# A change to a kernel

A Trainium2 kernel in raw Bass. Each change is traced through the code before it is run; then its result is given, and at the end why.

## The inputs

From the reference program:

~~~python
kernel_name = 'mk_gnn_ffn_d1_gnn_r32_9a3ad0'
~~~

The reference program's inputs, by name, type and shape:

~~~text
x: float32 [10000, 512]
src: int32 [10000]
dst: int32 [10000]
L0_gnn_Ws: float32 [8, 512, 64]
L0_gnn_Wb: float32 [8, 64]
L0_gnn_a_w: float32 [8, 128]
L0_gnn_a_b: float32 [8]
L0_ffn_w_up: float32 [64, 512]
L0_ffn_w_down: float32 [512, 64]
~~~

## The kernel

This version passes the check below. Parts that the changes do not touch are left out, as marked.

~~~python
import itertools
from contextlib import ExitStack
import concourse.bass as bass
from concourse import mybir
ALU = mybir.AluOpType
ACT = mybir.ActivationFunctionType
AX = mybir.AxisListType
F32 = mybir.dt.float32
F32R = mybir.dt.float32r
BF16 = mybir.dt.bfloat16
I32 = mybir.dt.int32
P = 128
BIG = 1.0e30
FAR = 20000
# ... lines 15 to 22 left out
class Chain:
    def __init__(self, eng, sem):
        self.eng, self.sem, self.base, self.n = eng, sem, 0, 0
    def mark(self, ins):
        ins.then_inc(self.sem, 1)
        self.n += 1
        return self.base + self.n
    def need(self, mark):
        self.eng.wait_ge(self.sem, mark)
    def link(self, ins):
        self.need(self.mark(ins))
    def enter(self, turn, per):
        self.start, self.per = self.base + self.n, per
        self.base, self.n = turn * per + self.start, 0
    def leave(self, turns):
        assert self.n == self.per, f"a turn of the loop marks {self.n} results, not {self.per}"
        self.base, self.n = self.start + turns * self.per, 0
def build(nc, x, src, dst, Ws, Wb, a_w, a_b, w_up, w_down, out):
    N, D = x.shape
    H, _, DH = Ws.shape
# ... lines 43 to 45 left out
    ET = 80
    EP = E // ET
    GR = 4
    NG = ET // GR
# ... lines 50 to 52 left out
    NT = 80
    DEN = D + 4
    RUN = DEN + H
    RW = RUN + H
# ... lines 57 to 59 left out
    YS = 8
    FS = 4
    XS = 28
    XI = 8
    TB = 4
# ... lines 65 to 68 left out
    rows = nc.dram_tensor("edge_rows", (P * ET + P, RW), F32, kind="Internal").ap()
# ... lines 70 to 72 left out
    with ExitStack() as ctx:
        def sb(name, shape, dt=F32):
            return ctx.enter_context(nc.sbuf_tensor(name, shape, dt))
# ... lines 76 to 79 left out
        xt_ps = bank[0:4]
        proj_ps = bank[2:4]
        sc_ps = bank[4:6]
# ... lines 83 to 85 left out
        shift = sb("shift", [P, P])
        before = sb("before", [P, P])
# ... lines 88 to 102 left out
        zrow = sb("zrow", [P, RW])
        const_s = sb("const_s", [P, H])
        dst_i = sb("dst_i", [P, ET], I32)
        nxt_i = sb("nxt_i", [P, ET], I32)
        prv_i = sb("prv_i", [P, 1], I32)
        src_i = sb("src_i", [P, ET], I32)
        gather_i = sb("gather_i", [P, NG, 2, GR], I32)
        dst_f = sb("dst_f", [P, ET])
        edge_no = sb("edge_no", [P, ET], I32)
        iota = sb("iota", [P, P])
        neg_a = sb("neg_a", [P, ET])
        neg_b = sb("neg_b", [P, ET])
        onehot = sb("onehot", [P, GR, P + NB], BF16)
        counted = sb("counted", [P, NB])
        zero_row = sb("zero_row", [P, 2])
        off = sb("off", [P, 1])
        gcol = sb("gcol", [P, ET])
        gates = sb("gates", [P, NG, H, GR + 1])
        headeq = sb("headeq", [P, ET])
# ... lines 122 to 127 stand in the diff
        x_in = sb("x_in", [P, QS, 2, D])
        xThi = sb("xThi", [P, 2, C, GR * P], F32R)
        xTlo = sb("xTlo", [P, 2, C, GR * P], F32R)
        bn_all = sb("bn_all", [P, NG1, GR - 1, 6])
        xsum = sb("xsum", [P, NG1])
# ... lines 133 to 136 left out
        meanT = sb("meanT", [P, NT])
# ... lines 138 to 143 left out
        xg = sb("xg", [P, 2, GR, D])
        xg_more = sb("xg_more", [P, 4, D])
        sdst = sb("sdst", [P, TB, GR, H])
        ssrc = sb("ssrc", [P, TB, GR, SW])
        xn = sb("xn", [P, 2, D])
        score = sb("score", [P, 2, H, GR + 1])
        mrun = sb("mrun", [P, 2, H, GR + 1])
# ... lines 151 to 155 left out
        row = sb("row", [P, 2, GR, RW])
        mB = sb("mB", [P, H, P])
        dB = sb("dB", [P, 2, P])
        egate = sb("egate", [P, P])
        cmask = sb("cmask", [P, P])
        gm = sb("gm", [P, H])
        wq_in = sb("wq_in", [P, H])
        wq = sb("wq", [P, H])
        tailrow = sb("tailrow", [P, D + H])
        fixrow = sb("fixrow", [P, RW])
        mtot = sb("mtot", [P, H])
        ab_in = sb("ab_in", [P, 2, H])
        ab = sb("ab", [P, 2, H])
        cden = sb("cden", [P, H])
# ... lines 170 to 205 left out
        src_table_out = sem("src_table_out")
        dst_table_out = sem("dst_table_out")
        idx_ready = sem("idx_ready")
# ... lines 209 to 221 left out
        pool_gate = sem("pool_gate")
# ... lines 223 to 250 left out
        normed = sem("normed")
        scored = sem("scored")
        exped = sem("exped")
        t2_done = sem("t2_done")
# ... lines 255 to 258 left out
        group_done = sem("group_done")
        w_ready = sem("w_ready")
        rows_out = [sem(f"rows_out{i}") for i in range(2)]
        aux_ready = sem("aux_ready")
        aux_done = sem("aux_done")
        most_done = sem("most_done")
        mB_ready = sem("mB_ready")
        tern_ready = sem("tern_ready")
        cross_in = sem("cross_in")
        cross_exp = sem("cross_exp")
        fix_got = sem("fix_got")
        fix_ready = sem("fix_ready")
        fix_out = sem("fix_out")
        x_got4 = [sem(f"x_got4_{i}") for i in range(YS)]
        rg_got = [sem(f"rg_got{i}") for i in range(FS)]
# ... lines 274 to 292 left out
        rows_v = rows[0:P * ET, :].rearrange("(p t) w -> p t w", t=ET)
# ... lines 294 to 306 left out
        def y_pair(a):
            home = (x_in[:].rearrange("p q k d -> p (q k d)"), xg[:].rearrange("p b r d -> p (b r d)"),
                    row[:, 0, :, :].rearrange("p r w -> p (r w)"))[a // 3]
            return home[:, a % 3 * 2 * RW:(a % 3 + 1) * 2 * RW].rearrange("p (k w) -> p k w", k=2)
# ... lines 311 to 340 left out
        def heads(ap):
            return ap.rearrange("p (h d) -> p h d", h=H)
        def over(ap, n):
            return ap.unsqueeze(2).to_broadcast([P, H, n])
        @block.sync
        def _(sp):
            def load(tile, slot, got):
                pair = x_in[:, slot, :, :] if got is x_got1 else y_pair(slot)[:, :, 0:D]
                if isinstance(tile, int) and tile == NT - 2:
                    sp.dma_start(pair[:, 0, :], x[TAIL0:N, :]).then_inc(got[slot], 16)
                else:
                    sp.dma_start(pair, x_main[:, bass.ds(tile, 2), :]).then_inc(got[slot], 16)
            def refill1(q, slot):
# ... lines 354 to 356 left out
                load(2 * q, slot, x_got1)
            for q in range(2):
                load(2 * q, q, x_got1)
            sp.wait_ge(pads_set, 6)
            dst2 = dst.rearrange("(p t) -> p t", t=ET)
            sp.dma_start(dst_i[0:EP, :], dst2).then_inc(idx_in, 16)
            sp.dma_start(src_i[0:EP, :], src.rearrange("(p t) -> p t", t=ET)).then_inc(idx_in, 16)
            sp.dma_start(nxt_i[0:EP - 1, :], dst[1:1 + (EP - 1) * ET].rearrange("(p t) -> p t", t=ET)).then_inc(idx_in, 16)
            sp.dma_start(nxt_i[EP - 1:EP, 0:ET - 1], dst[1 + (EP - 1) * ET:E].rearrange("(p t) -> p t", p=1)).then_inc(idx_in, 16)
            sp.dma_start(prv_i[1:EP, :], dst2[0:EP - 1, ET - 1:ET], allow_slow_non_contiguous=True).then_inc(idx_in, 16)
# ... lines 367 to 370 left out
            sp.dma_start(abb[:], a_b.partition_broadcast(P)).then_inc(bias_in, 16)
            for q in range(2, QS):
                load(2 * q, q, x_got1)
            sp.dma_start(up_sb[:], w_up).then_inc(ffw_in, 16)
            sp.dma_start(dn_sb[:], w_down.rearrange("(c k) f -> k c f", k=P)).then_inc(ffw_in, 16)
# ... lines 376 to 381 stand in the diff
                sp.wait_ge(tables_ready, k + 1)
                sp.dma_start(tab[0:FULL * P, :].rearrange("(p j) w -> p j w", j=FULL), sbt[:, 0:FULL, :]).then_inc(done, 16)
                sp.dma_start(tab[FULL * P:N, :], sbt[P - TN:P, FULL, :]).then_inc(done, 16)
            def rows_store(G, b):
                sp.wait_ge(group_done, G + 1)
                sp.dma_start(rows_v[:, bass.ds(G * GR, GR), :], row[:, b, :, :]).then_inc(rows_out[b], 16)
            for b in range(2):
                rows_store(b, b)
            with sp.Fori(1, 5) as i:
                for b in range(2):
                    rows_store(2 * i + b, b)
# ... lines 393 to 416 stand in the diff
                sp.wait_ge(o_ready, q + 1)
                sp.dma_start(out_main[:, bass.ds(2 * q, 2), :], o_pair(b)).then_inc(o_out[b], 16)
            with sp.Fori(0, NQ // YS - 2) as i:
                for slot in range(YS):
                    store(YS * i + slot, slot % 2)
                    load(2 * (YS * i + YS + slot), slot, x_got4)
            for slot in range(YS):
                store(NQ - 2 * YS + slot, slot % 2)
                load(2 * (NQ - YS + slot), slot, x_got4)
            for q in range(NQ - YS, NQ - 1):
# ... lines 427 to 433 left out
        def _(gp):
            ch = Chain(gp, pool_chain)
            lim_nodes = gp.to_reg(N - 1)
            lim_rows = gp.to_reg(P * ET + P - 1)
            gp.memset(dst_i[:], FAR).then_inc(pads_set, 1)
            gp.memset(nxt_i[:], FAR + 1).then_inc(pads_set, 1)
            gp.memset(prv_i[:], -1).then_inc(pads_set, 1)
            gp.memset(src_i[:], 0).then_inc(pads_set, 1)
            gp.iota(zero_i[:], [[0, 1]], base=P * ET, channel_multiplier=1).then_inc(pads_set, 1)
            gp.memset(zrow[:], 0.0).then_inc(pads_set, 1)
            gp.iota(edge_no[:], [[1, ET]], base=0, channel_multiplier=ET).then_inc(consts_set, 1)
            gp.iota(iota_i, [[1, P]], base=0, channel_multiplier=0).then_inc(iota_ready, 1)
# ... lines 446 to 455 left out
            gp.dma_start(rows[P * ET:P * ET + P, :], zrow[:]).then_inc(fill_out, 16)
# ... lines 457 to 460 left out
            def gather_x(t):
                gp.indirect_dma_start(x_slot(t), None, x, bass.IndirectOffsetOnAxis(ap=gather_i[:, t // GR, 1, t % GR:t % GR + 1], axis=0),
                                      bounds_check=lim_nodes, oob_is_err=False).then_inc(x_got2[x_sem(t)[0]], 16)
            def gather_src(G, b):
                for r in range(GR):
                    gp.indirect_dma_start(ssrc[:, G % TB, r, :], None, src_table, bass.IndirectOffsetOnAxis(ap=gather_i[:, G, 1, r:r + 1], axis=0),
                                          bounds_check=lim_nodes, oob_is_err=False).then_inc(src_got[b][r > 0], 16)
            def gather_dst(G, b):
                for r in range(GR):
                    gp.indirect_dma_start(sdst[:, G % TB, r, :], None, dst_table, bass.IndirectOffsetOnAxis(ap=gather_i[:, G, 0, r:r + 1], axis=0),
                                          bounds_check=lim_nodes, oob_is_err=False).then_inc(dst_got[b], 16)
            gp.wait_ge(idx_ready, 1)
            gp.sem_inc(pool_gate, 1)
# ... lines 474 to 476 left out
            for c in range(C):
                w = Wsb[:, c, :, :].rearrange("p h d -> p (h d)")
                gp.tensor_tensor(w, w, vbuf[:, 0, :], ALU.add).then_inc(shifted, 1)
            gp.wait_ge(gcol_ready, 1)
            ch.link(gp.memset(gates[:], -BIG))
            gp.tensor_copy(gates[:, :, :, 1:GR + 1],
                           gcol[:].rearrange("p (g s) -> p g s", s=GR).unsqueeze(2).to_broadcast([P, NG, H, GR])).then_inc(gates_ready, 1)
# ... lines 484 to 487 left out
            for n, t in enumerate(early):
                gp.wait_ge(lo1_done, 8 + 5 * n // 2)
                gp.sem_inc(pool_gate, 1)
                gather_x(t)
            gp.wait_ge(Whi_ready, C)
            gp.tensor_tensor(Wlo[:], Wsb[:].rearrange("p c h d -> p c (h d)"), Whi[:].bitcast(F32), ALU.subtract).then_inc(Wlo_ready, 1)
            gp.wait_ge(Wlo_ready, 1)
            gp.sem_inc(pool_gate, 1)
            for t in range(16, 20):
                gather_x(t)
            for j in range(XI):
                gp.wait_ge(lo1_done, NT - XI + j + 1)
                if j % GR == GR - 1:
                    gp.wait_ge(sq1_done, NT - XI + j + 1)
                gp.wait_ge(x_got2[j], 16)
                gp.sem_inc(pool_gate, 1)
# ... lines 504 to 510 stand in the diff
                    gp.wait_ge(dst_table_out, 32)
                    gp.sem_inc(pool_gate, 1)
                gather_dst(b, b)
            for G in range(2, NG):
                b = G % 2
                wait(gp, scored, G - TB + 1)
                wait(gp, normed, (G - TB + 1) * GR)
# ... lines 518 to 520 left out
                gp.sem_inc(pool_gate, 1)
                gather_src(G, b)
                gather_dst(G, b)
                for t in range(XA + 22 * (G - 2) // 9, XA + 22 * (G - 1) // 9):
                    gp.wait_ge(normed, t - (XS if t >= XA + XS else XA) + 1)
                    if x_sem(t)[1] > 32:
                        gp.wait_ge(x_got2[x_sem(t)[0]], x_sem(t)[1] - 16)
                    gp.sem_inc(pool_gate, 1)
# ... lines 529 to 539 stand in the diff
            gp.wait_ge(last_ready, 1)
# ... lines 541 to 551 stand in the diff
                    gp.indirect_dma_start(y_pair(a)[:, k, :], None, rows, bass.IndirectOffsetOnAxis(ap=where, axis=0),
                                          compute_op=ALU.add, bounds_check=lim_rows, oob_is_err=True).then_inc(rg_got[q % FS], 16)
        @block.scalar
        def _(act):
            def high1(t, b, r):
                act.wait_ge(t1_done, t + 1)
                act.activation(xThi[:, b, :, r * P:(r + 1) * P], xt_ps[r].rearrange("p (c n) -> p c n", c=C),
                               ACT.Copy).then_inc(hi1_done, 1)
            def scores1(g, b):
                act.wait_ge(s1_done, g + 1)
                wait(act, back_done, g - 1)
                act.activation(s_sb[:, b, :], sc_ps[b][0:4 * H, :], ACT.Copy).then_inc(s1_copied, 1)
            def group1(g, b):
                more, last = not isinstance(g, int) or g + 1 < NG1, x_in[:, 2 * (1 - b) + 1, 1, :]
                def col(tab):
                    return tab[:, bass.ds(g + 1, 1)]
                if more:
                    for r in range(GR):
                        wait(act, s1_done, g)
                        high1(GR * (g + 1) + r, 1 - b, r)
                        if r == GR - 2:
                            act.activation(junk[:, 0, :], last, ACT.Identity, accum_out=col(xsum)).then_inc(sum1_done, 1)
                    act.wait_ge(sum1_done, g + 2)
                    act.activation(col(xneg), col(xsum), ACT.Copy, scale=-1.0 / D).then_inc(neg1_done, 1)
                if not isinstance(g, int) or g >= 0:
                    scores1(g, b)
                if more:
                    act.wait_ge(neg1_done, g + 2)
                    act.activation(junk[:, 1, :], last, ACT.Square, bias=col(xneg), accum_out=col(xsq)).then_inc(sq1_done, GR)
# ... lines 581 to 583 left out
            for c in range(C):
                group1(2 + c, c % 2)
                act.wait_ge(shifted, c + 1)
                act.activation(Whi[:, c, :], Wsb[:, c, :, :].rearrange("p h d -> p (h d)"), ACT.Copy).then_inc(Whi_ready, 1)
# ... lines 588 to 595 left out
            def norm_tile(t):
# ... lines 597 to 600 left out
                act.activation(xn[:, r % 2, :], x_slot(t), ACT.Identity, bias=ssrc[:, G % TB, r, H:H + 1],
                               scale=ssrc[:, G % TB, r, H + 1:H + 2]).then_inc(normed, 1)
            def high2(t):
                act.wait_ge(t2_done, t + 1)
                wait(act, mm_done, t - 1)
                act.activation(xThi[:, t % 2, :, 0:P], xt_ps[t % 2].rearrange("p (c n) -> p c n", c=C),
                               ACT.Copy).then_inc(hi2_done, 1)
            def exps(G):
                act.wait_ge(scored, G + 1)
                act.activation(wc[:, G % 2, :, :, 1:GR + 1], expin[:, G % 2, :, :, :], ACT.Exp).then_inc(exped, 1)
            def distances(t):
                if t % GR == 0:
                    wait(act, onehot_ready, t // GR)
                act.activation(apart[:, t % GR, 0:P], iota[:], ACT.Abs, bias=neg_a[:, t:t + 1]).then_inc(apart_done, 1)
                act.activation(apart[:, t % GR, P:P + NB], iota[:, 0:NB], ACT.Abs, bias=neg_b[:, t:t + 1]).then_inc(apart_done, 1)
# ... lines 616 to 619 left out
            def ternary_out():
                act.wait_ge(aux_done, 3)
                act.activation(upT[:].rearrange("p c f -> p (c f)"), misc_ps[0].bitcast(BF16)[:, 0:C * F], ACT.Copy).then_inc(tern_ready, 1)
                act.activation(dnT[:], misc_ps[1].bitcast(BF16)[0:F, 0:D], ACT.Copy).then_inc(tern_ready, 1)
            act.wait_ge(ab_ready, 1)
            for t in range(GR):
                distances(t)
# ... lines 627 to 635 stand in the diff
                    if t + 1 < ET:
                        norm_tile(t + 1)
                    if t == 0:
# ... lines 639 to 651 stand in the diff
            def step(s, m, i=None):
                def on(q):
                    return not isinstance(q, int) or 0 <= q < NQ
                q0, a0, q1, a1, q2 = s, m % YS, s - 1, (m - 1) % YS, s - HLAG
                if on(q1):
                    act.wait_ge(qs_ready, q1 + 1)
                    for k in range(2):
                        act.activation(qm_tile(a1 % 2, k), yc_tile(a1 % 2, k), ACT.Copy, bias=MAGIC,
                                       scale=qv[:, a1, QSC, k:k + 1]).then_inc(qm_ready[k], 1)
                if on(q0):
                    act.wait_ge(rg_got[a0 % FS], 32 * behind(s, 0, FS, i, m) + 32)
                    for k in range(2):
                        ins = act.activation(sq_tile(k), y_pair(a0)[:, k, 0:D], ACT.Square, bias=y_pair(a0)[:, k, D:D + 1],
# ... lines 665 to 668 left out
                if on(q1):
                    act.wait_ge(qt_ready, 2 * q1 + 2)
                    wait(act, up_done, q1)
                    act.activation(qT[:], bank_pair[0][:], ACT.Copy, bias=-MAGIC).then_inc(qt_copied, 1)
                if on(q2):
                    act.wait_ge(ht_ready, q2 + 1)
                    wait(act, dn_done, q2 - 1)
                    act.activation(hqT[:, m % 2, :], ht_ps[0:F, 0:2 * P], ACT.Copy, bias=-MAGIC).then_inc(ht_copied, 1)
# ... lines 677 to 691 left out
        def _(pe):
# ... lines 693 to 723 left out
            pe.wait_ge(idx_ready, 1)
# ... lines 725 to 741 left out
            pe.wait_ge(aux_ready, 1)
            for k in range(2):
                mm = pe.matmul(misc_ps[0][:, k * P:(k + 1) * P], dB[:, k, :], identF[:], start=True, stop=True)
            mm.then_inc(aux_done, 1)
            pe.matmul(misc_ps[1][:, 0:1], inv_d[0:F, :], asum[0:F, 0:1], start=True, stop=True)
            pe.matmul(misc_ps[1][:, 1:2], inv_d[:], asum[:, 1:2], start=True, stop=True).then_inc(aux_done, 1)
            def turn2(t, r):
                pe.wait_ge(normed, t + 1)
# ... lines 750 to 753 left out
            def count(G, first, final):
                pe.wait_ge(onehot_ready, G + 1)
                for r in range(GR):
                    mm = pe.matmul(counts, onehot[:, r, 0:P], onehot[:, r, P:P + NB],
                                   start=(first and r == 0), stop=(final and r == GR - 1))
                mm.then_inc(counts_done if final else onehot_used, 1)
# ... lines 760 to 771 left out
            def ternary():
                pe.wait_ge(aux_ready, 2)
# ... lines 774 to 777 left out
                mm.then_inc(aux_done, 1)
            pe.wait_ge(Wlo_ready, 1)
            turn2(0, 0)
            for t in range(GR):
                turn2(t + 1, (t + 1) % GR)
                project(t, t)
                if t == 1:
                    ternary()
# ... lines 786 to 792 stand in the diff
                    project(t, r)
                    if r == 0:
                        count(i, False, False)
            def early_cross():
                pe.wait_ge(mB_ready, 1)
# ... lines 798 to 817 stand in the diff
                def on(q):
                    return not isinstance(q, int) or 0 <= q < NQ
                q1, b1, q2, b2 = s - 1, (m - 1) % 2, s - HLAG, (m - HLAG) % 2
                if on(q1):
                    wait(pe, qt_copied, q1)
# ... lines 823 to 847 left out
            for s in range(YS):
                step(s, s)
            with pe.Fori(1, NQ // YS) as i:
                for m in range(YS):
                    step(YS * i + m, m)
            for s in range(NQ, NQ + OLAG):
                step(s, s % YS)
        @block.vector
        def _(ve):
            ch = Chain(ve, dve_chain)
            ve.memset(inv_d[:], 1.0 / D)
            ve.memset(epsT[:], LN_EPS)
            ve.memset(magicN[:], -MAGIC)
            ve.memset(mrun[:], 0.0)
            ve.memset(den[:], 0.0)
# ... lines 863 to 868 stand in the diff
                    ve.wait_ge(x_got1[slot], loads)
                if r < GR - 1:
                    ve.bn_stats(bn_all[:, bass.ds(g, 1), r, :].rearrange("p o s -> p (o s)"), x_in[:, slot, r % 2, :]).then_inc(stats_done, 1)
                ve.wait_ge(hi1_done, t + 1)
                view = (slice(None), b, slice(None), slice(r * P, (r + 1) * P))
                ve.tensor_tensor(xTlo[view], xt_ps[r].rearrange("p (c n) -> p c n", c=C), xThi[view].bitcast(F32),
                                 ALU.subtract).then_inc(lo1_done, 1)
            def keep1(g, b):
                ve.wait_ge(back_done, g + 1)
                ve.tensor_copy(raw_s[:, bass.ds(GR * g, GR), :].rearrange("p t s -> p (t s)"),
                               misc_ps[b][:, 0:GR * 2 * H]).then_inc(kept, 1)
            def group1(g, b, loads):
                for r in range(GR):
                    if not isinstance(g, int) or g + 1 < NG1:
                        wait(ve, s1_done, g)
                        tile1(g + 1, GR * (g + 1) + r, 1 - b, r, 2 * (1 - b) + r // 2, loads)
                if not isinstance(g, int) or 0 < g:
# ... lines 886 to 893 left out
            ve.sem_inc(idx_ready, 1)
            ch.mark(ve.memset(gcol[:, 0:1], -BIG))
            ch.link(ve.tensor_tensor(gcol[:, 1:ET], dst_f[:, 1:ET], dst_f[:, 0:ET - 1], ALU.is_equal))
            ve.tensor_scalar(gcol[:, 1:ET], gcol[:, 1:ET], 1.0, BIG, ALU.subtract, ALU.mult).then_inc(gcol_ready, 1)
# ... lines 898 to 911 left out
            ve.sem_inc(wsum_ready, 1)
# ... lines 913 to 922 left out
            ve.tensor_tensor(wparts[:, :, 2 * H:4 * H], wts[:], wparts[:, :, 0:2 * H].bitcast(F32),
                             ALU.subtract).then_inc(wts_ready, 1)
            ve.wait_ge(Wmean_ready, 1)
            ve.scalar_tensor_tensor(vbuf[:, 0, :], wbb[:], 1.0 / D, misc_ps[1], ALU.mult, ALU.subtract).then_inc(shift_ready, 1)
# ... lines 927 to 943 left out
            ve.scalar_tensor_tensor(v_all[by_dve], v_all[by_dve], 1.0 / D, d_all[by_dve], ALU.mult, ALU.add).then_inc(var_ready, 1)
# ... lines 945 to 955 left out
            ch.mark(ve.tensor_scalar(src_tab[:, :, H], src_tab[:, :, H], 1.0, None, ALU.add))
# ... lines 957 to 959 left out
            ve.tensor_tensor(dst_tab[:], dst_tab[:], const_s[:].unsqueeze(1).to_broadcast([P, NT, H]), ALU.add).then_inc(tables_ready, 1)
            ve.wait_ge(iota_ready, 1)
            ch.mark(ve.tensor_copy(iota[:], iota_i))
            ch.mark(ve.memset(ones, 1.0))
            ch.mark(ve.tensor_copy(zero_row[:, 0:1], zero_i[:]))
            ch.link(ve.tensor_scalar(neg_a[:], dst_f[:], 0.5, 1.0 / FULL, ALU.add, ALU.mult))
            ch.link(ve.tensor_scalar(neg_a[:], neg_a[:], 0.5, MAGIC, ALU.subtract, ALU.add))
            ch.link(ve.tensor_scalar(neg_a[:], neg_a[:], MAGIC, float(P - 1), ALU.subtract, ALU.min))
            ch.link(ve.scalar_tensor_tensor(neg_b[:], neg_a[:], float(FULL), dst_f[:], ALU.mult, ALU.subtract))
            ch.mark(ve.tensor_scalar(zero_row[:, 1:2], zero_row[:, 0:1], 1.0, None, ALU.add))
            ch.link(ve.tensor_scalar(neg_a[:], neg_a[:], -1.0, None, ALU.mult))
            ve.sem_inc(ab_ready, 1)
            first, last = dst_f[:, 0:1], dst_f[:, ET - 1:ET]
            ch.link(ve.tensor_scalar(headeq[:], dst_f[:], first, 0.0, ALU.is_equal, ALU.add, accum_out=headcnt[:]))
            ch.mark(ve.tensor_copy(fx[:, 0:1], edge_no[:, 0:1]))
            ch.mark(ve.tensor_tensor(fx[:, 1:2], prv_i[:], dst_i[:, 0:1], ALU.is_equal))
            ch.mark(ve.tensor_tensor(fx[:, 2:3], nxt_i[:, ET - 1:ET], dst_i[:, 0:1], ALU.not_equal))
            ch.link(ve.tensor_scalar(fx[:, 3:4], headcnt[:], ET - 0.5, None, ALU.is_lt))
            ch.link(ve.tensor_tensor(fx[:, 4:5], fx[:, 2:3], fx[:, 3:4], ALU.max))
# ... lines 979 to 985 stand in the diff
            ch.mark(ve.tensor_reduce(asum[0:F, 0:1], up_sb[:], AX.X, ALU.add, apply_absolute_value=True))
            ch.link(ve.tensor_reduce(asum[:, 1:2], dn_sb[:].rearrange("p c f -> p (c f)"), AX.X, ALU.add, apply_absolute_value=True))
            ve.sem_inc(aux_ready, 1)
            ve.wait_ge(aux_done, 1)
            ch.link(ve.tensor_scalar(egate[:], misc_ps[0][:, 0:P], last, 1.0, ALU.is_equal, ALU.subtract))
            ch.mark(ve.tensor_scalar(egate[:], egate[:], BIG, None, ALU.mult))
            ch.mark(ve.scalar_tensor_tensor(cmask[:], misc_ps[0][:, P:2 * P], last, before[:], ALU.is_equal, ALU.mult))
            def low2(t, r):
# ... lines 994 to 996 left out
                ve.tensor_tensor(xTlo[view], xt_ps[r % 2].rearrange("p (c n) -> p c n", c=C), xThi[view].bitcast(F32),
                                 ALU.subtract).then_inc(lo2_done, 1)
            def scores(G, turn, b, q):
                gate = gates[:, bass.ds(G, 1), :, :].rearrange("p o h s -> p (o h) s")
                s = score[:, b, :, 1:GR + 1]
                m = mrun[:, b, :, :]
                ve.wait_ge(src_got[b][0], 16 * turn + 16)
                ve.wait_ge(src_got[b][1], 16 * (GR - 1) * turn + 16 * (GR - 1))
                ve.wait_ge(dst_got[b], 16 * GR * turn + 16 * GR)
                ch.mark(ve.tensor_copy(score[:, b, :, 0], mrun[:, 1 - b, :, GR]))
                mark = ch.mark(ve.tensor_tensor(s, sdst[:, q, :, :].rearrange("p s h -> p h s"),
                                                ssrc[:, q, :, 0:H].rearrange("p s h -> p h s"), ALU.add))
                yield
                ch.need(mark)
                mark = ch.mark(ve.scalar_tensor_tensor(s, s, 0.2, s, ALU.mult, ALU.max))
                yield
                ch.need(mark)
                mark = ch.mark(ve.tensor_tensor_scan(m.rearrange("p h s -> p (h s)"), gate.rearrange("p h s -> p (h s)"),
                                                     score[:, b, :, :].rearrange("p h s -> p (h s)"), 0.0, ALU.add, ALU.max))
                yield
                ch.need(mark)
                ch.mark(ve.tensor_tensor(expin[:, b, 0, :, :], s, m[:, :, 1:GR + 1], ALU.subtract))
                mark = ch.mark(ve.tensor_tensor(expin[:, b, 1, :, :], m[:, :, 0:GR], gate[:, :, 1:GR + 1], ALU.add))
                yield
                ch.need(mark)
                ve.tensor_tensor(expin[:, b, 1, :, :], expin[:, b, 1, :, :], m[:, :, 1:GR + 1], ALU.subtract).then_inc(scored, 1)
                yield
            def weights(G, turn, b):
# ... lines 1025 to 1038 left out
                ve.tensor_tensor(both, both, rd[:, b, :, :].unsqueeze(1).to_broadcast([P, 2, H, GR]), ALU.mult).then_inc(w_ready, 1)
                yield
                wait(ve, rows_out[b], 16 * turn)
# ... lines 1042 to 1044 left out
            def fold(t, b, r, small, last):
                prev = row[:, b, r - 1, 0:D] if r > 0 else row[:, 1 - b, GR - 1, 0:D]
                if r >= GR - 2 and last:
                    ve.wait_ge(most_done, r - GR + 3)
                elif r > 0:
                    ch.need(fold.mark)
                ch.mark(ve.tensor_tensor(heads(carry[:, r % 2, :]), heads(prev), over(wc[:, b, 1, :, r + 1], DH), ALU.mult))
                next(small, None)
                ve.wait_ge(mm_done, t + 1)
                ve.tensor_tensor(heads(vbuf[:, r % 2, :]), heads(proj_ps[r % 2]), over(wc[:, b, 0, :, r + 1], DH), ALU.mult).then_inc(v_done, 1)
                if not last or r < GR - 2:
                    low2(t + 2, r)
                else:
                    next(small, None)
                next(small, None)
                ve.wait_ge(v_done, t + 1)
                fold.mark = ch.mark(ve.scalar_tensor_tensor(row[:, b, r, 0:D], carry[:, r % 2, :], 1.0, vbuf[:, r % 2, :],
                                                            ALU.mult, ALU.add, accum_out=rowsum[:, b, r:r + 1]))
                def means(lo):
                    ch.need(fold.mark)
                    return ve.tensor_scalar(row[:, b, lo:r + 1, D], rowsum[:, b, lo:r + 1], -1.0 / D, None, ALU.mult)
                if r == GR - 1:
                    means(r if last else 0).then_inc(group_done, 1)
                elif r >= GR - 3 and last:
                    means(0 if r == GR - 3 else r).then_inc(most_done, 1)
                else:
                    next(small, None)
            mlast, dlast = mrun[:, 1, :, GR], den[:, 1, :, GR]
            def early_cross():
                yield
                ve.wait_ge(aux_done, 4)
                for k in range(2):
                    v = mB[:, 4 * k:4 * k + 4, :]
                    mark = ch.mark(ve.tensor_tensor(v, sc_ps[k].rearrange("p (h q) -> p h q", h=4),
                                                    egate[:].unsqueeze(1).to_broadcast([P, 4, P]), ALU.add))
                    yield
                    ch.need(mark)
                    mark = ch.mark(ve.tensor_reduce(gm[:, 4 * k:4 * k + 4], v, AX.X, ALU.max))
                    yield
                ch.need(mark)
                ve.tensor_tensor(wq_in[:], mlast, gm[:], ALU.subtract).then_inc(cross_in, 1)
                yield
            def early_last():
                ve.wait_ge(counts_done, 1)
                ve.tensor_tensor_scan(counted[:], ones, counts, 0.0, ALU.mult, ALU.add).then_inc(counted_ready, 1)
                yield
                ve.wait_ge(off_done, 1)
                mark = ch.mark(ve.tensor_tensor(off[:], off_ps, zero_row[:, 1:2], ALU.subtract))
                yield
                ch.need(mark)
                mark = ch.mark(ve.tensor_scalar(counted[:], counted[:], off[:], None, ALU.add))
                yield
                ch.need(mark)
                mark = ch.mark(ve.scalar_tensor_tensor(counted[:], counts, 0.5, counted[:], ALU.is_gt, ALU.mult))
                yield
# ... lines 1100 to 1119 stand in the diff
            ch.mark(ve.tensor_scalar(whalf[:, 0, :], wsc[:], 0.5, None, ALU.mult))
            ch.mark(ve.tensor_scalar(qsc[:], wsc[:], 1.0 / QMAX, None, ALU.mult))
            ch.link(ve.tensor_scalar(whalf[:, 1, :], wsc[:], -0.5, None, ALU.mult))
            ch.link(ve.tensor_scalar(tern[0:F, :], up_sb[:], whalf[0:F, 1, 0:1], None, ALU.is_lt))
            ch.link(ve.scalar_tensor_tensor(up_t[:], up_sb[:], whalf[0:F, 0, 0:1], tern[0:F, :], ALU.is_gt, ALU.subtract))
            dn2, dt2 = dn_sb[:].rearrange("p c f -> p (c f)"), dn_t[:].rearrange("p c f -> p (c f)")
            ch.link(ve.tensor_scalar(tern[:, 0:C * F], dn2, whalf[:, 1, 1:2], None, ALU.is_lt))
            ch.link(ve.scalar_tensor_tensor(dt2, dn2, whalf[:, 0, 1:2], tern[:, 0:C * F], ALU.is_gt, ALU.subtract))
            ve.sem_inc(aux_ready, 1)
            ve.wait_ge(gates_ready, 1)
            for part in (scores(0, 0, 0, 0), weights(0, 0, 0)):
                for _ in part:
                    pass
            ch.need(ch.base + ch.n)
            low2(1, 1)
            group(0, 0, 0, 0)
            group(1, 0, 1, 1)
            with ve.Fori(1, NG // TB) as i:
                ch.enter(i - 1, 20 * TB)
                for k in range(TB):
# ... lines 1140 to 1168 stand in the diff
            ve.sem_inc(fix_ready, 1)
            def step(s, m, i=None):
                def on(q):
                    return not isinstance(q, int) or 0 <= q < NQ
                def val(a, k):
                    return qv[:, a, k, :]
                q0, q2, q3 = s, s - HLAG, s - OLAG
                a0, a2, a3 = m % YS, (m - HLAG) % YS, (m - OLAG) % YS
                y0 = y_pair(a0)
                h1, h2 = hid2[:, 0, :, :], hid2[:, 1, :, :]
                mk = {}
                if on(q0):
                    ve.wait_ge(rg_got[a0 % FS], 32 * behind(s, 0, FS, i, m) + 32)
                    wait(ve, qm_ready[1], q0 - 1)
                    for k in range(2):
                        ins = ve.tensor_scalar(yc_tile(a0 % 2, k), y0[:, k, 0:D], y0[:, k, D:D + 1], None, ALU.add)
                    ins.then_inc(y_ready, 1)
                if on(q2):
                    ve.wait_ge(relu_ready, q2 + 1)
                    ve.tensor_scalar(h1, hid[:], QMAX, MAGIC, ALU.min, ALU.add).then_inc(h1_ready, 1)
# ... lines 1189 to 1245 left out
~~~

## The check

Each version is built for the chip and then run in the instruction-level simulator with its race detector on. The run must end, and the outputs must be finite and agree with the reference within bounds. A version can fail by a data race, a semaphore race, a deadlock, NaN or inf, wrong values, a read of memory that it has not written, or a refusal by the build. The simulator fills memory that was never written with NaN and refuses most reads of bytes that still belong to an earlier tile.

## Change 1, to the kernel above

~~~diff
--- before.py
+++ after.py
@@ -122,6 +122,9 @@
         headcnt = sb("headcnt", [P, 1])
         fx = sb("fx", [P, 8])
         fix_idx = sb("fix_idx", [P, 1], I32)
+        fix_early = sb("fix_early", [P, 1], I32)
+        in_last = sb("in_last", [P, GR])
+        fixstat = sb("fixstat", [P, 2 * H])
         zero_i = sb("zero_i", [P, 1], I32)
         last_sb = sb("last_sb", [P, NB], I32)
         last_end = sb("last_end", [P, 2], I32)
@@ -376,6 +379,8 @@
             with sp.Fori(1, NQ // QS - 1) as i:
                 for slot in range(QS):
                     refill1(QS * i + slot, slot)
+            sp.wait_ge(idx_ready, 1)
+            sp.dma_start(rows_v[:, ET - GR:ET, :], row[:, 1, GR - 1, :].unsqueeze(1).to_broadcast([P, GR, RW])).then_inc(src_table_out, 16)
             for slot in range(QS):
                 refill1(NQ - QS + slot, slot)
             for k, (tab, sbt, done) in enumerate(((src_table, src_tab, src_table_out), (dst_table, dst_tab, dst_table_out))):
@@ -393,24 +398,26 @@
             sp.wait_ge(normed, XA)
             for q in range(3):
                 load(2 * q, q, x_got4)
-            with sp.Fori(5, NG // 2 - 1) as i:
+            with sp.Fori(5, NG // 2 - 2) as i:
                 for b in range(2):
                     rows_store(2 * i + b, b)
+            rows_store(NG - 4, 0)
+            rows_store(NG - 3, 1)
+            sp.wait_ge(normed, ET - 2 * GR)
+            for q in range(3, 6):
+                load(2 * q, q, x_got4)
             rows_store(NG - 2, 0)
             sp.wait_ge(most_done, 1)
             sp.dma_start(rows_v[:, ET - GR:ET - 2, :], row[:, 1, 0:GR - 2, :]).then_inc(rows_out[1], 16)
+            sp.wait_ge(rows_out[0], 16 * (NG // 2))
+            for q in range(6, YS):
+                load(2 * q, q, x_got4)
             sp.wait_ge(most_done, 2)
             sp.dma_start(rows_v[:, ET - 2, :], row[:, 1, GR - 2, :]).then_inc(rows_out[1], 16)
             sp.wait_ge(group_done, NG)
             sp.dma_start(rows_v[:, ET - 1, :], row[:, 1, GR - 1, :]).then_inc(rows_out[1], 16)
             sp.wait_ge(last_ready, 1)
             sp.dma_start(last_tail.rearrange("n o -> o n"), last_sb[P - 1:P, FULL:NB]).then_inc(tail_put, 16)
-            for q in range(3, YS):
-                if q == 3:
-                    sp.wait_ge(normed, ET)
-                if q == 6:
-                    sp.wait_ge(rows_out[0], 16 * (NG // 2))
-                load(2 * q, q, x_got4)
             sp.wait_ge(tail_put, 16)
             sp.dma_start(last_end[P - TN:P, 0:1], last_tail).then_inc(tail_in, 16)
             def store(q, b):
@@ -504,7 +511,7 @@
                 gather_x(XS + j)
             for b in range(2):
                 if b == 0:
-                    gp.wait_ge(src_table_out, 32)
+                    gp.wait_ge(src_table_out, 48)
                     gp.sem_inc(pool_gate, 1)
                 gather_src(b, b)
                 if b == 0:
@@ -529,11 +536,18 @@
                     gather_x(t)
             ch.link(gp.memset(fixrow[:], 0.0))
             gp.wait_ge(rows_out[0], 16 * (NG // 2))
+            gp.wait_ge(rows_out[1], 16 * (NG // 2 - 1))
+            gp.sem_inc(pool_gate, 1)
+            gp.indirect_dma_start(fixrow[:], None, rows, bass.IndirectOffsetOnAxis(ap=fix_early[:], axis=0),
+                                  bounds_check=lim_rows, oob_is_err=False).then_inc(fix_got, 16)
+            def means(q):
+                a = q % YS
+                gp.wait_ge(x_got4[a], 16 * (q // YS) + 16)
+                return gp.tensor_scalar(y_pair(a)[:, :, D], meanT[:, 2 * q:2 * q + 2], -0.5, None, ALU.mult)
+            for q in range(FS):
+                ch.link(means(q))
+            gp.wait_ge(fix_ready, 1)
             gp.wait_ge(rows_out[1], 16 * (NG // 2 - 1) + 16 * 3)
-            gp.sem_inc(pool_gate, 1)
-            gp.indirect_dma_start(fixrow[:], None, rows, bass.IndirectOffsetOnAxis(ap=fix_idx[:], axis=0),
-                                  bounds_check=lim_rows, oob_is_err=False).then_inc(fix_got, 16)
-            gp.wait_ge(fix_ready, 1)
             gp.sem_inc(pool_gate, 1)
             gp.indirect_dma_start(rows, bass.IndirectOffsetOnAxis(ap=fix_idx[:], axis=0), fixrow[:], None,
                                   bounds_check=lim_rows, oob_is_err=False).then_inc(fix_out, 16)
@@ -541,11 +555,11 @@
             gp.wait_ge(fix_out, 16)
             for q in range(NQ):
                 a = q % YS
-                gp.wait_ge(x_got4[a], 16 * (q // YS) + 16)
                 wait(gp, y_ready, q - FS + 1)
                 if q == NQ - 1:
                     gp.wait_ge(tail_in, 16)
-                ch.link(gp.tensor_scalar(y_pair(a)[:, :, D], meanT[:, 2 * q:2 * q + 2], -0.5, None, ALU.mult))
+                if q >= FS:
+                    ch.link(means(q))
                 gp.sem_inc(pool_gate, 1)
                 for k in range(2):
                     where = last_sb[:, 2 * q + k:2 * q + k + 1] if q < NQ - 1 else last_end[:, k:k + 1]
@@ -627,9 +641,6 @@
             onehots(0)
             norm_tile(0)
             for G in range(NG):
-                if G == NG - 1:
-                    act.wait_ge(scored, NG)
-                    act.activation(mB[:], over(mrun[:, 1, :, GR], P), ACT.Copy).then_inc(mB_ready, 1)
                 for r in range(GR):
                     t = G * GR + r
                     high2(t)
@@ -639,13 +650,17 @@
                         exps(0)
                     if t == 2:
                         ternary_out()
+                    if t == GR * (NG - 1) - 1:
+                        act.wait_ge(scored, NG)
+                        act.activation(mB[:], over(mrun[:, 1, :, GR], P), ACT.Copy).then_inc(mB_ready, 1)
                     if G < NG - 1:
                         distances(t + GR)
+                    elif r == 1:
+                        act.wait_ge(cross_in, 1)
+                        act.activation(wq[:], wq_in[:], ACT.Exp).then_inc(cross_exp, 1)
                 if G < NG - 1:
                     exps(G + 1)
                     onehots(G + 1)
-            act.wait_ge(cross_in, 1)
-            act.activation(wq[:], wq_in[:], ACT.Exp).then_inc(cross_exp, 1)
             act.wait_ge(cross_in, 2)
             act.activation(ab[:], ab_in[:], ACT.Exp).then_inc(cross_exp, 1)
             act.activation(warm[:, 1:2], epsT[:], ACT.Sqrt)
@@ -786,7 +801,7 @@
                 if t == 3:
                     pe.wait_ge(tern_ready, 2)
                     count(0, True, False)
-            with pe.Fori(1, NG - 1) as i:
+            with pe.Fori(1, NG - 2) as i:
                 for r in range(GR):
                     t = GR * i + r
                     turn2(t + 1, (r + 1) % GR)
@@ -798,20 +813,24 @@
                 for h in range(H):
                     mm = pe.transpose(sc_ps[h // 4][:, (h % 4) * P:(h % 4 + 1) * P], mB[:, h, :], identF[:])
                 mm.then_inc(aux_done, 1)
-            for t in range(GR * (NG - 1), ET):
+            for t in range(GR * (NG - 2), ET):
                 if t + 1 < ET:
                     turn2(t + 1, (t + 1) % GR)
                 project(t, t % GR)
+                if t == GR * (NG - 2):
+                    count(NG - 2, False, False)
+                if t == GR * (NG - 1) - 1:
+                    early_cross()
                 if t == GR * (NG - 1):
                     count(NG - 1, False, True)
-                    early_cross()
                 if t == GR * (NG - 1) + 1:
                     pe.wait_ge(counted_ready, 1)
                     pe.matmul(off_ps, before[:], counted[:, NB - 1:NB], start=True, stop=True).then_inc(off_done, 1)
-            pe.wait_ge(aux_ready, 3)
-            pe.matmul(xt_ps[0], cmask[:], tailrow[:, 0:D], start=True, stop=True)
-            pe.matmul(sc_ps[0][:, 0:H], cmask[:], tailrow[:, D:D + H], start=True, stop=True)
-            pe.matmul(sc_ps[0][:, H:2 * H], shift[:], gm[:], start=True, stop=True).then_inc(aux_done, 1)
+                    pe.wait_ge(aux_ready, 3)
+                    pe.matmul(sc_ps[0][:, 0:H], cmask[:], tailrow[:, D:D + H], start=True, stop=True)
+                    pe.matmul(sc_ps[0][:, H:2 * H], shift[:], gm[:], start=True, stop=True).then_inc(aux_done, 1)
+            pe.wait_ge(aux_ready, 4)
+            pe.matmul(xt_ps[0], cmask[:], tailrow[:, 0:D], start=True, stop=True).then_inc(aux_done, 1)
             pe.wait_ge(fix_ready, 1)
             pe.wait_ge(tern_ready, 2)
             def step(s, m):
@@ -863,6 +882,7 @@
             ve.memset(wc[:], 0.0)
             ve.memset(hq[:], 0.0)
             ve.memset(row[:, :, :, D:DEN], 0.0)
+            ve.memset(row[:, 1, GR - 1, DEN:RW], 0.0)
             ch.mark(ve.memset(row[:, 1, GR - 1, 0:D], 0.0))
             def tile1(g, t, b, r, slot, loads):
                 if r % 2 == 0:
@@ -979,7 +999,11 @@
             ch.link(ve.tensor_tensor(fx[:, 5:6], fx[:, 4:5], fx[:, 1:2], ALU.mult))
             ch.link(ve.tensor_scalar(fx[:, 5:6], fx[:, 5:6], 1.0, -float(FAR), ALU.subtract, ALU.mult))
             ch.link(ve.tensor_tensor(fx[:, 6:7], fx[:, 0:1], headcnt[:], ALU.add))
+            ch.mark(ve.tensor_scalar(fx[:, 7:8], headcnt[:], ET - GR + 0.5, float(FAR), ALU.is_gt, ALU.mult))
             ch.link(ve.scalar_tensor_tensor(fix_idx[:], fx[:, 6:7], 1.0, fx[:, 5:6], ALU.subtract, ALU.add))
+            ch.mark(ve.tensor_tensor(in_last[:], headcnt[:].to_broadcast([P, GR]), iota[:, ET - GR + 1:ET + 1], ALU.is_equal))
+            ch.link(ve.tensor_tensor(fx[:, 6:7], fx[:, 6:7], fx[:, 7:8], ALU.add))
+            ch.mark(ve.scalar_tensor_tensor(fix_early[:], fx[:, 6:7], 1.0, fx[:, 5:6], ALU.subtract, ALU.add))
             ch.mark(ve.tensor_copy(dB[:, 0, :], last.to_broadcast([P, P])))
             ch.mark(ve.tensor_copy(dB[:, 1, :], first.to_broadcast([P, P])))
             ve.wait_ge(ffw_in, 32)
@@ -1100,20 +1124,71 @@
                 ch.need(mark)
                 ve.tensor_scalar(last_sb[:], counted[:], zero_row[:, 0:1], None, ALU.add).then_inc(last_ready, 1)
                 yield
-            def group(G, turn, b, q, last=False):
-                small = itertools.chain(early_last(), early_cross()) if last else scores(G + 1, turn + b, 1 - b, (q + 1) % TB)
+            def group(G, turn, b, q):
+                small = scores(G + 1, turn + b, 1 - b, (q + 1) % TB)
                 for r in range(GR):
-                    if r == 2 and not last:
+                    if r == 2:
                         for _ in small:
                             pass
                         small = weights(G + 1, turn + b, 1 - b)
                     if r == 0:
                         ve.wait_ge(w_ready, G + 1)
                         wait(ve, group_done, G)
-                    plain = (r == 2 and not last) or (r == 0 and isinstance(G, int) and G == 0)
-                    fold(G * GR + r, b, r, iter(()) if plain else small, last)
+                    plain = r == 2 or (r == 0 and isinstance(G, int) and G == 0)
+                    fold(G * GR + r, b, r, iter(()) if plain else small, False)
                 for _ in small:
                     pass
+            fa, fden, fmax = heads(fixrow[:, 0:D]), fixstat[:, 0:H], fixstat[:, H:2 * H]
+            def add_last(r):
+                ch.link(ve.scalar_tensor_tensor(fixrow[:, 0:D], row[:, 1, r, 0:D], in_last[:, r:r + 1], fixrow[:, 0:D],
+                                                ALU.mult, ALU.add))
+            def cross_weight():
+                yield
+                ve.wait_ge(cross_exp, 1)
+                ch.mark(ve.tensor_tensor(tailrow[:, D:D + H], dlast, wq[:], ALU.mult))
+                ch.need(ch.base + ch.n)
+                ve.sem_inc(aux_ready, 1)
+                yield
+            def fix_stats():
+                ve.wait_ge(fix_got, 16)
+                ch.link(ve.scalar_tensor_tensor(fixstat[:], row[:, 1, 0, DEN:RW], in_last[:, 0:1], fixrow[:, DEN:RW], ALU.mult, ALU.add))
+                for r in range(1, GR):
+                    ch.link(ve.scalar_tensor_tensor(fixstat[:], row[:, 1, r, DEN:RW], in_last[:, r:r + 1], fixstat[:], ALU.mult, ALU.add))
+            def cross_gain():
+                gmax = sc_ps[0][:, H:2 * H]
+                ve.wait_ge(aux_done, 5)
+                ch.link(ve.tensor_tensor(mtot[:], fmax, gmax, ALU.max))
+                ch.mark(ve.tensor_tensor(ab_in[:, 0, :], fmax, mtot[:], ALU.subtract))
+                ve.tensor_tensor(ab_in[:, 1, :], gmax, mtot[:], ALU.subtract).then_inc(cross_in, 1)
+                add_last(0)
+                ve.wait_ge(cross_exp, 2)
+                ch.mark(ve.tensor_tensor(fden, fden, ab[:, 0, :], ALU.mult))
+                ch.link(ve.tensor_tensor(cden[:], sc_ps[0][:, 0:H], ab[:, 1, :], ALU.mult))
+                ch.link(ve.tensor_tensor(cden[:], cden[:], fden, ALU.add))
+                ch.link(ve.tensor_scalar(cden[:], cden[:], 0.5, None, ALU.max))
+                ch.link(ve.reciprocal(cden[:], cden[:]))
+                ch.mark(ve.tensor_tensor(ab[:, 0, :], fden, cden[:], ALU.mult))
+                ch.link(ve.tensor_tensor(ab[:, 1, :], ab[:, 1, :], cden[:], ALU.mult))
+            def last_group():
+                G, small = NG - 1, cross_weight()
+                for _ in early_cross():
+                    pass
+                ve.wait_ge(w_ready, NG)
+                ve.wait_ge(group_done, G)
+                fold(GR * G, 1, 0, small, True)
+                for _ in small:
+                    pass
+                last = early_last()
+                next(last)
+                fold(GR * G + 1, 1, 1, iter(()), True)
+                for _ in last:
+                    pass
+                fix_stats()
+                cross_gain()
+                fold(GR * G + 2, 1, 2, iter(()), True)
+                add_last(1)
+                add_last(2)
+                fold(GR * G + 3, 1, 3, iter(()), True)
             low2(0, 0)
             ve.wait_ge(aux_done, 2)
             ch.link(ve.tensor_scalar(wsc[:], misc_ps[1][:, 0:2], 1.0 / F, Q_EPS, ALU.mult, ALU.max))
@@ -1140,29 +1215,14 @@
                     group(TB * i - 2 + k, 2 * i - 1 + k // 2, k % 2, (k + 2) % TB)
             ch.leave(NG // TB - 1)
             group(NG - 2, NG // 2 - 1, 0, 2)
-            group(NG - 1, NG // 2 - 1, 1, 3, last=True)
+            last_group()
             ve.wait_ge(group_done, NG)
             ch.need(ch.base + ch.n)
-            ve.wait_ge(cross_exp, 1)
-            ch.link(ve.tensor_tensor(tailrow[:, D:D + H], dlast, wq[:], ALU.mult))
             ch.link(ve.tensor_tensor(heads(tailrow[:, 0:D]), heads(row[:, 1, GR - 1, 0:D]), over(tailrow[:, D:D + H], DH), ALU.mult))
             ve.sem_inc(aux_ready, 1)
-            ve.wait_ge(aux_done, 5)
-            ve.wait_ge(fix_got, 16)
-            gmax = sc_ps[0][:, H:2 * H]
-            ch.link(ve.tensor_tensor(mtot[:], fixrow[:, RUN:RW], gmax, ALU.max))
-            ch.mark(ve.tensor_tensor(ab_in[:, 0, :], fixrow[:, RUN:RW], mtot[:], ALU.subtract))
-            ve.tensor_tensor(ab_in[:, 1, :], gmax, mtot[:], ALU.subtract).then_inc(cross_in, 1)
-            ve.wait_ge(cross_exp, 2)
-            fa, fden = heads(fixrow[:, 0:D]), fixrow[:, DEN:RUN]
-            ch.mark(ve.tensor_tensor(fden, fden, ab[:, 0, :], ALU.mult))
-            ch.link(ve.tensor_tensor(cden[:], sc_ps[0][:, 0:H], ab[:, 1, :], ALU.mult))
-            ch.link(ve.tensor_tensor(cden[:], cden[:], fden, ALU.add))
-            ch.link(ve.tensor_scalar(cden[:], cden[:], 0.5, None, ALU.max))
-            ch.link(ve.reciprocal(cden[:], cden[:]))
-            ch.mark(ve.tensor_tensor(ab[:, 0, :], fden, cden[:], ALU.mult))
-            ch.link(ve.tensor_tensor(ab[:, 1, :], ab[:, 1, :], cden[:], ALU.mult))
+            add_last(GR - 1)
             ch.mark(ve.tensor_tensor(fa, fa, over(ab[:, 0, :], DH), ALU.mult))
+            ve.wait_ge(aux_done, 6)
             ch.link(ve.tensor_tensor(heads(vbuf[:, 0, :]), heads(xt_ps[0]), over(ab[:, 1, :], DH), ALU.mult))
             ch.link(ve.scalar_tensor_tensor(fixrow[:, 0:D], fixrow[:, 0:D], 1.0, vbuf[:, 0, :], ALU.mult, ALU.add, accum_out=fixsum[:]))
             ch.link(ve.tensor_scalar(fixrow[:, D:D + 1], fixsum[:], -1.0 / D, None, ALU.mult))
~~~

### Trace

1. Hunks in order.
 - New SBUF tiles `fix_early`, `in_last`, `fixstat` (about 84 bytes per partition).
 - SP pre-fills `rows_v[:, 76:80, :]` from `row[:, 1, 3, :]`, incrementing `src_table_out`. The y loads for q = 3..7 move earlier.
 - Pool waits `src_table_out` 48, gathers `fixrow` by `fix_early`, and moves four `means` forward.
 - ACT moves `mB` and the `wq` exponent.
 - PE peels group 18, moves `early_cross`, and splits the correction matmuls (`sc_ps[0]`, `xt_ps[0]`).
 - DVE adds a memset and index arithmetic. `last_group` replaces `group(..., last=True)`, and the tail shrinks.

2. Pre-fill. Its source is columns 0..RW of `row[:, 1, 3]`. Memsets cover `0:D`, `D:DEN` and the new `DEN:RW`, so every byte is written. The memset of `0:D` is marked last, and `ve.sem_inc(idx_ready, 1)` comes later; the lines between are left out. The source repeats with step 0, which the Trainium skill allows for a DMA source. `src_table_out` reaches 16 + 32 = 48 and Pool waits for all 48, so a partial mixture cannot pass. `gather_src` follows that wait and the scores follow the gather, so the first DVE overwrite of `row[:, 1, 3]` comes after the pre-fill.

3. Index arithmetic. `iota[:, 77:81]` lies inside 128 columns, so `in_last[r]` is 1 where `headcnt` = 77 + r. `fx7` is FAR when `headcnt` > 76.5. `fix_idx` reads `fx6` under a link before `fx6` is rewritten, and the same wait covers `fx7`. `fix_early` is therefore p*80 + headcnt - 1 with column at most 75, or is raised by FAR (20000) or 40000. The limit is 10367, so a raised index is skipped and `fixrow` stays at its memset zero. The mark on `fix_early` is covered by the later link on `asum`.

4. Does a count on `aux_ready` or `aux_done` slip? `aux_ready`: 1 after `asum`, 2 after `tern`, 3 in `cross_weight`, 4 after `tailrow[:, 0:D]`. `aux_done`: 1 and 2 early, 3 ternary, 4 transposes, 5 the `sc_ps[0]` pair, 6 `xt_ps[0]`. DVE waits for 4, 5 and 6 at the matching reads. The numbers agree.

5. Deadlock around tile 75. PE at t = 75 issues `turn2(76)` and `project(75)`, then waits `mB_ready`. ACT raises it after `high2(75)`, `norm_tile(76)` and `scored` 20. DVE exhausts `scores(19)` at r = 2 of group 18, before `fold(74)`. `fold(75)` runs `low2(77)`, which needs `turn2(77)` at PE t = 76, after `early_cross`. All of these advance.

6. Deadlock in the last group. DVE completes `early_cross` first, raising `cross_in` to 1. `fold(76)` needs `low2(78)`: ACT `norm_tile(78)` precedes its `cross_in` wait at r = 1, which is already met, and PE issues `turn2(78)` before its t = 77 waits. `cross_weight` then raises `aux_ready` to 3. `next(last)` waits `counts_done` from PE t = 76 and raises `counted_ready`. `fold(77)` needs `turn2(79)`, which PE reaches after `counted_ready` and `aux_ready` 3, both already raised. `cross_gain` waits `aux_done` 5 and then `cross_exp` 2; ACT's remaining tile work needs only `mm_done` 78. No cycle is found.

7. PSUM. Do the transposes clear an open `counts` group? The eight transposes fill all 512 columns of banks 4 and 5. The older code read `counts` again after `off_done`, which followed those transposes on PE, so `counts` cannot be in those banks. `off_ps` also has to be elsewhere, since in the old order it was written after the transposes and before DVE read them. The later `sc_ps[0]` write waits `aux_ready` 3, after DVE's bank reads. `xt_ps[0]` waits `aux_ready` 4, past the last `low2`.

8. Earlier loads. q = 3..5 land in `xg` after `normed` 72. The slot map is left out; with x_in used once and 28 rotating slots, tiles 72..79 sit beyond the first eight, which fits 72. q = 6, 7 overwrite `row[:, 0]`. `fold(76)` reads `row[:, 0, 3]` as `prev`, but SP first waits `most_done` 1, raised by `fold(77)`, and then `rows_out[0]` 160. The read is ordered first.

9. Can Pool's wait for `rows_out[1]` 144 be met by a mixture? The tenth increment belongs to the partial store after `most_done` 1. DVE's `weights(19)` has `wait(ve, rows_out[b], 16 * turn)` = 144 before that, so the ninth store is complete before the tenth begins. The wait has one meaning.

10. Values. `fix_stats` selects the statistics from the gathered row or from one of four rows in SBUF. `add_last(0)` follows `fold(76)`, 1 and 2 follow `fold(78)`, 3 follows `group_done` 20. The scale `ab[:, 0]` is applied only after all four. The `DEN:RUN` columns of `fixrow` are no longer rescaled, and the shown y steps read only columns 0..D.

11. Gather against partial store. Nothing orders the Pool gather from `rows` with the SP store of columns 76 and 77, since `fix_got` is awaited only after `most_done` 1. Columns 78 and 79 come after `fix_got`. By step 3 the gather touches columns up to 75 or skips, so no byte is shared. A whole-operand view of `rows` would report an overlap, and the pre-fill of rows that no index reaches suggests such a view for the written check. The Trainium skill does not say.

12. Pool's early `means(0..3)` wait for `x_got4` and write column D, outside the loaded `0:D`. The later loop skips them for q below FS, so each is done once.

13. Waits, counts and values agree. The riskiest access is the early gather from `rows` beside the store of columns 76 and 77, closed byte for byte by `fix_early`'s FAR term. The forecast is a pass, with a data race over `rows` as the main alternative.

Verdict before the run: it passes the check (chance of passing: 60 in 100).

### Result

The version passed the check.

## Why change 1 passed

A near version failed with a data race:

~~~text
RaceCondition: Single-core race (core 0)
WRITE(xg) without proper synchronization with prior op READ(xg) which is Activation instruction #491, but this WRITE is only synchronized with Activation instructions through #490. The current op is SDMA packets on HWDGE queue of SP (qSPDynamicHW) engines 0,1,2,3,4,5,6,7,8,9,10,11,12,13,14,15 (#81 on engine 0).
Prior Instruction I-2304 : ACT Activation wait:S[t2_done]>=69 out=[dt.float32@xn_set:[[1024, 128], [1, 512]]] in=[dt.float32@xg_set+3072:[[4096, 128], [1, 512]], dt.float32@ssrc_set+68:[[160, 128], [1, 1]], dt.float32@ssrc_set+69:[[160, 128], [1, 1]], 0] func=ActivationFunctionType.Identity  update:S[normed]++1
[cut]
~~~

From that version to this one:

~~~diff
--- before.py
+++ after.py
@@ -403,8 +403,8 @@
                     rows_store(2 * i + b, b)
             rows_store(NG - 4, 0)
-            sp.wait_ge(normed, ET - 4 * GR)
+            rows_store(NG - 3, 1)
+            sp.wait_ge(normed, ET - 2 * GR)
             for q in range(3, 6):
                 load(2 * q, q, x_got4)
-            rows_store(NG - 3, 1)
             rows_store(NG - 2, 0)
             sp.wait_ge(most_done, 1)
@@ -651,10 +651,10 @@
                     if t == 2:
                         ternary_out()
-                    if t == GR * (NG - 1) - 2:
+                    if t == GR * (NG - 1) - 1:
                         act.wait_ge(scored, NG)
                         act.activation(mB[:], over(mrun[:, 1, :, GR], P), ACT.Copy).then_inc(mB_ready, 1)
                     if G < NG - 1:
                         distances(t + GR)
-                    elif r == 0:
+                    elif r == 1:
                         act.wait_ge(cross_in, 1)
                         act.activation(wq[:], wq_in[:], ACT.Exp).then_inc(cross_exp, 1)
@@ -820,5 +820,5 @@
                 if t == GR * (NG - 2):
                     count(NG - 2, False, False)
-                if t == GR * (NG - 1) - 2:
+                if t == GR * (NG - 1) - 1:
                     early_cross()
                 if t == GR * (NG - 1):
~~~

The riskiest place is the early reuse of `xg` as y slots. `load(2 * q, q, x_got4)` for q = 3..5 writes it while late tiles may still be read by `norm_tile`. One line that holds is `sp.wait_ge(normed, ET - 2 * GR)`, that is 72, so tiles 0..71 are normed first. The repair also moves `rows_store(NG - 3, 1)` ahead of the loads; it waits for `group_done` 18, after `low2(73)`, and likely orders them as well, so the run does not show which of the two was needed.

The near version waited `ET - 4 * GR` = 64. Its message names the pair: an SP DMA write of `xg` against Activation #491, which reads `xg_set+3072` with scalars at `ssrc_set+68` and `+69`. Offset 3072 is buffer 1, row 2. The `ssrc` offset gives slot 1, row 2, which with the `t2_done` wait of 69 is likely tile 70. The SP queue was ordered only through #490, likely tile 69, which `fold` of tile 67 needs through `low2(t + 2)` before `group_done` 17. The second row of q = 5 writes elements 2660 to 3171, and the read covers 3072 to 3583, so the overlap is elements 3072 to 3171.

Tile 70 in the seventh row of `xg` fits tiles 64..71 filling its eight rows. 72 then covers all of them, and tiles 72..79 lie elsewhere. `x_slot` is left out, so that map is likely, not printed. The rule, that a write must be ordered after a prior read of the same bytes, comes from the message.

On a chip. No chip run of this version is shown, and a pass in the simulator leaves that open.

The trace in hindsight. The forecast was right. Step 8 decided it: it tied the `xg` loads to `normed` 72, though its slot map rested on left-out lines; the near version's message supports it.

Step 6 is false in "ACT's remaining tile work needs only mm_done 78": `high2` also has `act.wait_ge(t2_done, t + 1)`, which is 80 for tile 79. PE reaches that `turn2` after waits already met, so no cycle follows.

Step 11's open doubt is settled for the simulator: the early gather beside the store of columns 76 and 77 was not reported. Its guess about why the pre-fill exists is not settled. Step 7 placed `counts` and `off_ps` by inference, their definitions being left out.

To carry over. When a load into a reused buffer is moved earlier, find the last tile that still reads that buffer and check that the awaited count includes that tile's read.
